# A change to a kernel

A Trainium2 kernel in Tile for eight cores. Each change is traced through the code before it is run; then its result is given, and at the end why.

## The inputs

From the reference program:

~~~python
kernel_name = 'mk_macaron_d1_jaxref_r8_24dc01'
~~~

The reference program's inputs, by name, type and shape, before any split over the cores:

~~~text
L0_attn_x: bfloat16 [4, 512, 128]
L0_attn_Wk: bfloat16 [128, 128]
L0_attn_Wq: bfloat16 [128, 128]
L0_attn_Wv: bfloat16 [128, 128]
L0_attn_Wa: bfloat16 [128, 128]
L0_attn_Wb: bfloat16 [128, 128]
L0_ffn_Wqkv: bfloat16 [6, 128, 3072]
L0_ffn_q_scale: bfloat16 [6, 64]
L0_ffn_k_scale: bfloat16 [6, 64]
L0_ffn_Wo: bfloat16 [6, 1024, 128]
L0_ffn_ln_g: bfloat16 [6, 128]
L0_ffn_ln_b: bfloat16 [6, 128]
L0_ffn_W1: bfloat16 [6, 128, 682]
L0_ffn_b1: bfloat16 [6, 682]
L0_ffn_W2: bfloat16 [6, 341, 128]
L0_ffn_b2: bfloat16 [6, 128]
~~~

## The kernel

This version passes the check below.

~~~python
import numpy as np
import ml_dtypes
import concourse.bass as bass
from concourse import mybir
BF = mybir.dt.bfloat16
F32 = mybir.dt.float32
AF = mybir.ActivationFunctionType
OP = mybir.AluOpType
AX = mybir.AxisListType
BFN = ml_dtypes.bfloat16
DEPTH = 6
NH = 34
MB = 162
EXP_SET = "natural_log_exp_and_others"
GELU_SET = "gelu_and_others"
GROUPS = [list(range(8))]
def input_shard_spec():
    return {"L0_attn_x": (("core_a", "core_b"), None, None)}
def _tables():
    half = np.arange(0, 64, 2, dtype=np.float64)
    inv_freq = 1.0 / 10000.0 ** (half / 64)
    base = (half + 0.4 * 64) / (1.4 * 64)
    def rot(pos, inv, mul):
        m = np.zeros((64, 64))
        th = pos * inv_freq
        sc = base ** (pos / 16.0)
        sc = (1.0 / sc if inv else sc) * mul
        i = np.arange(32)
        m[i, i] = np.cos(th) * sc
        m[i, i + 32] = -np.sin(th) * sc
        m[i + 32, i + 32] = np.cos(th) * sc
        m[i + 32, i] = np.sin(th) * sc
        out = np.zeros((128, 128))
        out[:64, :64] = m.T
        out[64:, 64:] = m.T
        return out
    rope = np.zeros((3, 128, 32, 128))
    for p in range(32):
        rope[0, :, p, :] = rot(p, False, 8.0)
        rope[1, :, p, :] = rot(p, True, 1.0)
        rope[2, :, p, :] = rot(p - 32, True, 1.0)
    t = {"rope": rope.reshape(3, 128, 32 * 128).astype(BFN)}
    NEG = -1e30
    i = np.arange(32)[:, None]
    j = np.arange(32)[None, :]
    prev = np.where(j >= i, 0.0, NEG)
    own = np.where(j <= i, 0.0, NEG)
    ms = np.zeros((2, 128, 64))
    for par in range(2):
        for w in range(4):
            pv = np.full((32, 32), NEG) if (par == 0 and w == 0) else prev
            ms[par, w * 32:(w + 1) * 32, :32] = pv
            ms[par, w * 32:(w + 1) * 32, 32:] = own
    t["pt"] = ms.astype(BFN)
    t["flag"] = np.stack([np.zeros((128, 1)), np.ones((128, 1))]).astype(np.float32)
    sel = np.zeros((128, 8, 32))
    for b in range(8):
        for e in range(2):
            sel[e * 64:(e + 1) * 64, b, 2 * b + e] = 1.0
    selT = np.zeros((128, 2, 8, 128))
    for b in range(8):
        for e in range(2):
            selT[2 * b + e, 0, b, e * 64:(e + 1) * 64] = 1.0
            selT[32 + 2 * b + e, 1, b, e * 64:(e + 1) * 64] = 1.0
    oneh = np.zeros((128, 4, MB))
    for i in range(4):
        oneh[i, i, :] = 1.0
    cen = np.eye(128) - 1.0 / 128
    one = np.full((128, 128), 1.0 / 128)
    t["csta"] = np.concatenate([np.eye(128), cen, one, sel.reshape(128, 256)], axis=1).astype(BFN)
    t["cstb"] = np.concatenate([selT.reshape(128, 2048), oneh.reshape(128, 4 * MB)], axis=1).astype(BFN)
    t["cstf"] = np.concatenate([np.eye(128), cen, one], axis=1).astype(np.float32)
    return t
def kernel(tc, ins, outs):
    nc = tc.nc
    out = outs[0]
    tb = {k: nc.inline_tensor(v, name="tbl_" + k) for k, v in _tables().items()}
    pid = nc.partition_id()
    par = pid % 2
    ACT, DVE, PE = mybir.EngineType.Activation, mybir.EngineType.DVE, mybir.EngineType.PE
    from contextlib import ExitStack
    with ExitStack() as es:
        cp = es.enter_context(tc.tile_pool(name="const", bufs=1))
        wk = es.enter_context(tc.tile_pool(name="work", bufs=2))
        st = es.enter_context(tc.tile_pool(name="state", bufs=2))
        ps = es.enter_context(tc.tile_pool(name="psb", bufs=3, space=bass.MemoryType.PSUM))
        pss = es.enter_context(tc.tile_pool(name="pss", bufs=2, space=bass.MemoryType.PSUM))
        def big():
            return ps.tile([128, 1024], F32, name="big")
        def sm():
            return pss.tile([128, 512], F32, name="sm")
        x_in = ins["L0_attn_x"]
        xr = x_in[0]
        xt = cp.tile([128, 2, 128], BF, name="xt")
        xh = cp.tile([NH, 128], BF, name="xh")
        csta = cp.tile([128, 128 * 3 + 256], BF, name="csta")
        cstb = cp.tile([128, 2048 + 4 * MB], BF, name="cstb")
        cstf = cp.tile([128, 384], F32, name="cstf")
        flag = cp.tile([128, 1], F32, name="flag")
        ptab0 = cp.tile([128, 64], BF, name="ptab0")
        ptab1 = cp.tile([128, 64], BF, name="ptab1")
        wp = es.enter_context(tc.tile_pool(name="wq", bufs=3))
        wq_tiles = []
        def load_wq(k):
            if k < 2 * DEPTH:
                t_ = wp.tile([128, 3072], BF, name="wqkv")
                nc.sync.dma_start(out=t_[:], in_=ins["L0_ffn_Wqkv"][k % DEPTH])
                wq_tiles.append(t_)
        rope = [cp.tile([128, 32, 128], BF, name=f"rope{i}") for i in range(3)]
        w1 = [cp.tile([128, 682], BF, name=f"w1_{l}") for l in range(DEPTH)]
        wo = [cp.tile([128, 8, 128], BF, name=f"wo{l}") for l in range(DEPTH)]
        w2 = [cp.tile([114, 3, 128], BF, name=f"w2_{l}") for l in range(DEPTH)]
        vrow = cp.tile([24, 128], BF, name="vrow")
        btab = cp.tile([128, DEPTH, 2, 128], BF, name="btab")
        b2t = cp.tile([128, DEPTH, 128], BF, name="b2t")
        nc.vector.memset(btab[:], 0.0)
        nc.vector.memset(b2t[:], 0.0)
        nc.sync.dma_start(out=xt[:], in_=xr[bass.ds(par * 256, 256), :].rearrange("(t p) d -> p t d", p=128))
        nc.sync.dma_start(out=xh[:], in_=xr[bass.ds(par * 222, NH), :])
        nc.sync.dma_start(out=csta[:], in_=tb["csta"][:])
        nc.sync.dma_start(out=cstf[:], in_=tb["cstf"][:])
        for i, k in enumerate(["L0_ffn_q_scale", "L0_ffn_k_scale"]):
            for e in range(2):
                nc.gpsimd.dma_start(out=vrow[6 * i:6 * i + 6, e * 64:(e + 1) * 64], in_=ins[k][:, :])
        nc.gpsimd.dma_start(out=vrow[12:18, :], in_=ins["L0_ffn_ln_g"][:, :])
        nc.gpsimd.dma_start(out=vrow[18:24, :], in_=ins["L0_ffn_ln_b"][:, :])
        nc.sync.dma_start(out=flag[:], in_=tb["flag"][bass.ds(par, 1)].rearrange("o p c -> (o p) c"))
        load_wq(0)
        nc.sync.dma_start(out=cstb[:], in_=tb["cstb"][:])
        for i in (1, 2, 0):
            nc.sync.dma_start(out=rope[i][:], in_=tb["rope"][i].rearrange("p (a b) -> p a b", b=128))
        nc.sync.dma_start(out=ptab0[:], in_=tb["pt"][bass.ds(par, 1)].rearrange("o p c -> (o p) c"))
        nc.sync.dma_start(out=ptab1[:], in_=tb["pt"][1])
        for i, r0 in enumerate((0, 114, 227)):
            nc.gpsimd.dma_start(out=btab[i:i + 1, :, :, 0:114], in_=ins["L0_ffn_b1"][:, :].rearrange("l (h f) -> l h f", h=2)[:, :, r0:r0 + 114].unsqueeze(0))
        nc.gpsimd.dma_start(out=b2t[3:4, :, :], in_=ins["L0_ffn_b2"][:, :].unsqueeze(0))
        load_wq(1)
        for l in range(DEPTH):
            nc.sync.dma_start(out=wo[l][:], in_=ins["L0_ffn_Wo"][l].rearrange("(b p) m -> p b m", p=128))
            nc.sync.dma_start(out=w1[l][:], in_=ins["L0_ffn_W1"][l])
            for i, r0 in enumerate((0, 114, 227)):
                nc.sync.dma_start(out=w2[l][:, i, :], in_=ins["L0_ffn_W2"][l][r0:r0 + 114, :])
        wat = {}
        for k in ("Wk", "Wq", "Wv", "Wa", "Wb"):
            wat[k] = cp.tile([128, 128], BF, name="at_" + k)
            nc.sync.dma_start(out=wat[k][:], in_=ins["L0_attn_" + k][:, :])
        ident = csta[:, 0:128]
        cen = csta[:, 128:256]
        onesd = csta[:, 256:384]
        sel = csta[:, 384:640].rearrange("p (b m) -> p b m", b=8)
        selT = cstb[:, 0:2048].rearrange("p (k b m) -> p k b m", k=2, b=8)
        oneh = cstb[:, 2048:2048 + 4 * MB].rearrange("p (l m) -> p l m", l=4)
        identf = cstf[:, 0:128]
        cenf = cstf[:, 128:256]
        onesf = cstf[:, 256:384]
        epsn = cp.tile([128, 1], F32, name="epsn")
        nc.vector.memset(epsn[:], 1e-5)
        lnb8 = cp.tile([128, 1], F32, name="lnb8")
        nc.vector.memset(lnb8[:], float(8.0 * np.log(2.0)))
        rrt = [cp.tile([128, 160], BF, name=f"rr{t}") for t in range(2)]
        sqq1 = cp.tile([128, 8, 160], BF, name="sqq1")
        for t in range(2):
            nc.vector.memset(rrt[t][:], 0.0)
        nc.vector.memset(sqq1[:], 0.0)
        qsf = cp.tile([128, 2, DEPTH], F32, name="qsf")
        qinv = cp.tile([128, 2, DEPTH], F32, name="qinv")
        tmpq = cp.tile([128, 2, DEPTH], F32, name="tmpq")
        selq = cp.tile([128, 2, DEPTH, 8, 32], BF, name="selq")
        lng = cp.tile([128, 2, DEPTH], F32, name="lng")
        lnbz = cp.tile([128, DEPTH, 3, 32], BF, name="lnbz")
        nc.vector.memset(lnbz[:], 0.0)
        def prep_vec():
            vp = pss.tile([128, 1024], BF, name="smt", tag="sm")
            nc.tensor.transpose(vp[:, 0:24], vrow[:], ident[0:24, 0:24])
            nc.vector.tensor_copy(qsf[:].rearrange("p a l -> p (a l)"), vp[:, 0:12])
            nc.vector.tensor_copy(lng[:].rearrange("p a l -> p (a l)"), vp[:, 12:24])
            nc.vector.tensor_tensor(tmpq[:], qsf[:], qsf[:], OP.mult)
            nc.vector.tensor_scalar(tmpq[:], tmpq[:], float(2.0 ** -80), float(2.0 ** -39), OP.is_lt, OP.mult)
            nc.vector.tensor_tensor(qsf[:], qsf[:], tmpq[:], OP.add)
            nc.vector.tensor_tensor(tmpq[:], qsf[:], qsf[:], OP.mult)
            nc.vector.reciprocal(qinv[:], tmpq[:])
        def prep_lnb():
            for i in range(3):
                nc.vector.tensor_copy(lnbz[:, :, i, i], lng[:, 1, :])
        def prep_sel(l):
            for i in range(2):
                nc.vector.tensor_scalar(selq[:, i, l], sel, qinv[:, i, l:l + 1], None, OP.mult)
        def prep_ffn(l):
            bp = sm()
            for h in range(2):
                for i, r0 in enumerate((0, 114, 227)):
                    nc.tensor.matmul(bp[0:32, h * 128:h * 128 + 114], lnbz[:, l, i, :], w1[l][:, h * 341 + r0:h * 341 + r0 + 114], start=(i == 0), stop=(i == 2))
            bv = btab[0:3, l, :, 0:114]
            nc.vector.tensor_tensor(bv, bv, bp[0:3, 0:256].rearrange("p (h f) -> p h f", h=2)[:, :, 0:114], OP.add)
            nc.vector.tensor_scalar(w1[l][:], w1[l][:], lng[:, 0, l:l + 1], None, OP.mult)
            nc.vector.memset(w2[l][0:1, 2, :], 0.0)
        XF = cp.tile([128, 290], F32, name="XF")
        def load_x():
            tp = pss.tile([128, 1024], BF, name="smt", tag="sm")
            nc.tensor.transpose(tp[:, 0:NH], xh[:], ident[0:NH, 0:NH])
            nc.tensor.transpose(tp[:, NH:NH + 128], xt[:, 0, :], ident)
            nc.tensor.transpose(tp[:, NH + 128:NH + 256], xt[:, 1, :], ident)
            nc.vector.tensor_copy(XF[:], tp[:, 0:290])
        def rstd_of(var_ps, n, tag):
            pool = cp if tag == "m" else wk
            lv = pool.tile([128, n], F32, name="lv" + tag, tag="lv" + tag)
            nc.scalar.activation(lv[:], var_ps, AF.Ln, bias=epsn[:])
            rs = pool.tile([128, n], F32, name="rs" + tag, tag="rs" + tag)
            nc.scalar.activation(rs[:], lv[:], AF.Exp, scale=-0.5)
            return rs
        def ln_fm(dst, src, n):
            xc = sm()
            nc.tensor.matmul(xc[:, 0:n], cenf, src, start=True, stop=True)
            sq = cp.tile([128, n], F32, name="lnsq", tag="lnsq")
            nc.scalar.activation(sq[:], xc[:, 0:n], AF.Square)
            vp = sm()
            nc.tensor.matmul(vp[:, 0:n], onesf, sq[:], start=True, stop=True)
            rs = rstd_of(vp[:, 0:n], n, "m")
            nc.vector.tensor_tensor(dst, xc[:, 0:n], rs[:], OP.mult)
        class Tile_:
            def __init__(self, t, l, X, Xm, Xn, sh):
                self.t, self.l, self.X, self.Xm, self.Xn, self.sh = t, l, X, Xm, Xn, sh
                self.w = wq_tiles[sh["k"]]
                self.nk = 160 if t else 128
                self.k0 = 128 * t
                self.ko = 32 if t else 0
            def K(self):
                xs, rawk, w, l = self.sh["xs"], self.sh["rawk"], self.w, self.l
                pk = big()
                c0 = self.k0 + self.ko
                for b in range(8):
                    nc.tensor.matmul(pk[:, b * 128:(b + 1) * 128], w[:, 1024 + b * 128:1024 + (b + 1) * 128], xs[:, c0:c0 + 128], start=True, stop=True)
                if self.t:
                    ph = sm()
                    for b in range(8):
                        nc.tensor.matmul(ph[:, b * 32:(b + 1) * 32], w[:, 1024 + b * 128:1024 + (b + 1) * 128], xs[:, 128:160], start=True, stop=True)
                nc.scalar.activation(rawk[:, :, c0:c0 + 128], pk[:].rearrange("p (b c) -> p b c", b=8), AF.Identity, scale=qsf[:, 1, l:l + 1])
                if self.t:
                    nc.vector.tensor_scalar(rawk[:, :, 128:160], ph[:, 0:256].rearrange("p (b c) -> p b c", b=8), qsf[:, 1, l:l + 1], None, OP.mult)
            def SK(self):
                rawk, sqk, l, nk = self.sh["rawk"], self.sh["sqk"], self.l, self.nk
                a, e = self.k0, self.k0 + nk
                nc.vector.tensor_tensor(sqk[:, :, a:e], rawk[:, :, a:e], rawk[:, :, a:e], OP.mult)
            def NK(self):
                rawk, sqk, l, nk = self.sh["rawk"], self.sh["sqk"], self.l, self.nk
                a, e = self.k0, self.k0 + nk
                self.n2 = sm()
                for b in range(8):
                    nc.tensor.matmul(self.n2[32:64, 0:nk], selq[:, 1, l, b, :], sqk[:, b, a:e], start=(b == 0), stop=(b == 7))
            def Q(self):
                xs, w, l = self.sh["xs"], self.w, self.l
                m0 = 32 + 128 * self.t
                p = big()
                for b in range(8):
                    nc.tensor.matmul(p[:, b * 128:(b + 1) * 128], w[:, b * 128:(b + 1) * 128], xs[:, m0:m0 + 128], start=True, stop=True)
                self.rawq = wk.tile([128, 8, 128], BF, name="rawq")
                nc.scalar.activation(self.rawq[:].rearrange("p b c -> p (b c)"), p[:], AF.Identity, scale=qsf[:, 0, l:l + 1])
            def SQ(self):
                l, nk, rawq = self.l, self.nk, self.rawq
                if self.t:
                    sqq = sqq1
                    nc.vector.tensor_tensor(sqq1[:, :, 32:160], rawq[:], rawq[:], OP.mult)
                else:
                    sqq = wk.tile([128, 8, 128], BF, name="sqq0", bufs=1)
                    nc.vector.tensor_tensor(sqq[:], rawq[:], rawq[:], OP.mult)
                self.sqq = sqq
            def NQ(self):
                l, nk, sqq = self.l, self.nk, self.sqq
                for b in range(8):
                    nc.tensor.matmul(self.n2[0:32, 0:nk], selq[:, 0, l, b, :], sqq[:, b, :], start=(b == 0), stop=(b == 7))
                self.nf = wk.tile([64, 160], F32, name="nf")
                nc.vector.tensor_scalar(self.nf[:, 0:nk], self.n2[0:64, 0:nk], 1e-24, None, OP.max)
            def NR(self):
                nk = self.nk
                lnn = wk.tile([64, 160], F32, name="lnn")
                nc.scalar.activation(lnn[:, 0:nk], self.nf[:, 0:nk], AF.Ln, scale=65536.0)
                nc.scalar.activation(rrt[self.t][0:64, 0:nk], lnn[:, 0:nk], AF.Exp, bias=lnb8[0:64], scale=-0.5)
            def V(self, hh):
                if hh == 0:
                    self.v2 = wk.tile([128, 4, 512], BF, name="v2")
                xs, w = self.sh["xs"], self.w
                p = big()
                for wl in (2 * hh, 2 * hh + 1):
                    g = 4 * self.t + wl
                    for e in range(2):
                        wv = w[:, 2048:3072].rearrange("p (b f) -> p b f", f=128)[:, :, e * 64:(e + 1) * 64]
                        nc.tensor.matmul(p[e * 64:(e + 1) * 64, (wl % 2) * 512:(wl % 2) * 512 + 512], xs[:, g * 32:g * 32 + 64], wv, start=True, stop=True)
                nc.scalar.activation(self.v2[:, 2 * hh:2 * hh + 2, :], p[:].rearrange("p (a b) -> p a b", a=2), AF.Copy)
            def V0(self):
                self.V(0)
            def V1(self):
                self.V(1)
            def HK(self):
                rawk, rr = self.sh["rawk"], rrt[self.t]
                c0 = self.k0 + self.ko
                if self.t:
                    ph = sm()
                    for b in range(8):
                        nc.tensor.matmul(ph[:, b * 32:(b + 1) * 32], selT[:, 1, b, :], rr[:, 0:32], start=True, stop=True)
                    rh = rawk[:, :, 128:160]
                    nc.vector.tensor_tensor(rh, rh, ph[:, 0:256].rearrange("p (b c) -> p b c", b=8), OP.mult)
                p = big()
                for b in range(8):
                    nc.tensor.matmul(p[:, b * 128:(b + 1) * 128], selT[:, 1, b, :], rr[:, self.ko:self.ko + 128], start=True, stop=True)
                rk = rawk[:, :, c0:c0 + 128]
                nc.vector.tensor_tensor(rk, rk, p[:].rearrange("p (b c) -> p b c", b=8), OP.mult)
            def HQ(self):
                p = big()
                for b in range(8):
                    nc.tensor.matmul(p[:, b * 128:(b + 1) * 128], selT[:, 0, b, :], rrt[self.t][:, self.ko:self.ko + 128], start=True, stop=True)
                rq = self.rawq[:].rearrange("p b c -> p (b c)")
                nc.vector.tensor_tensor(rq, rq, p[:], OP.mult)
            def rope_(self, ri, srcv, dst, on_act):
                p = big()
                for i in range(32):
                    nc.tensor.matmul(p[:, i * 32:(i + 1) * 32], rope[ri][:, i, :], srcv[:, :, :, i], start=True, stop=True)
                src = p[:].rearrange("p (i c) -> p c i", i=32)
                if on_act:
                    nc.scalar.activation(dst, src, AF.Copy)
                else:
                    nc.vector.tensor_copy(dst, src)
            def RP(self):
                self.kk = wk.tile([128, 8, 4, 64], BF, name="kk")
                g0 = 4 * self.t
                rw = self.sh["rawk"][:].rearrange("p b (w i) -> p b w i", i=32)
                self.rope_(2, rw[:, :, g0:g0 + 4, :], self.kk[:].rearrange("p b w j -> p (b w) j")[:, :, 0:32], True)
            def RO(self):
                g0 = 4 * self.t
                rw = self.sh["rawk"][:].rearrange("p b (w i) -> p b w i", i=32)
                self.rope_(1, rw[:, :, g0 + 1:g0 + 5, :], self.kk[:].rearrange("p b w j -> p (b w) j")[:, :, 32:64], True)
            def RQ(self):
                self.qq = wk.tile([128, 8, 4, 32], BF, name="qq")
                self.rope_(0, self.rawq[:].rearrange("p b (w i) -> p b w i", i=32), self.qq[:].rearrange("p b w i -> p (b w) i"), True)
            def scores(self, last):
                mS = ptab1 if self.t else ptab0
                S = big()
                for e in range(2):
                    nc.tensor.matmul(S[:, e * 512:(e + 1) * 512].rearrange("p (b j) -> p b j", j=64), ident, mS[:].unsqueeze(1).to_broadcast([128, 8, 64]), start=True, stop=False)
                for b in range(8):
                    for wl in range(4):
                        for e in range(2):
                            r0 = e * 64
                            oc = e * 512 + b * 64
                            nc.tensor.matmul(S[wl * 32:wl * 32 + 32, oc:oc + 64], self.qq[r0:r0 + 64, b, wl, :], self.kk[r0:r0 + 64, b, wl, :], start=False, stop=(last and b == 7))
                return S
            def S1(self):
                S = self.scores(True)
                self.nmax = wk.tile([128, 16], BF, name="nmax")
                nc.vector.tensor_reduce(self.nmax[:], S[:].rearrange("p (h j) -> p h j", j=64), AX.X, OP.max, negate=True)
            def S2(self):
                self.S = self.scores(False)
            def EX(self):
                S = self.S
                for e in range(2):
                    nc.tensor.matmul(S[:, e * 512:(e + 1) * 512].rearrange("p (b j) -> p b j", j=64), ident, self.nmax[:, e * 8:(e + 1) * 8].unsqueeze(2).to_broadcast([128, 8, 64]), start=False, stop=True)
                self.P = wk.tile([128, 2, 64, 8], BF, name="P")
                nc.scalar.activation(self.P[:].rearrange("p e j b -> p e b j"), S[:].rearrange("p (e b j) -> p e b j", e=2, j=64), AF.Exp)
            def SM(self):
                P = self.P
                den = wk.tile([128, 16], F32, name="den")
                rden = wk.tile([128, 16], BF, name="rden")
                nc.vector.tensor_reduce(den[:].rearrange("p (e b) -> p e b", e=2), P[:].rearrange("p e j b -> p e b j"), AX.X, OP.add)
                with nc.allow_low_precision("softmax row factor"):
                    nc.vector.reciprocal(rden[:], den[:])
                nc.vector.tensor_tensor(P[:], P[:], rden[:].rearrange("p (e b) -> p e b", e=2).unsqueeze(2).to_broadcast([128, 2, 64, 8]), OP.mult)
            def TR(self):
                pb = pss.tile([128, 8, 128], BF, name="smt", tag="sm")
                for b in range(8):
                    nc.tensor.transpose(pb[:, b, :], self.P[:].rearrange("p e j b -> p b (e j)")[:, b], ident)
                self.PT = wk.tile([128, 8, 128], BF, name="PT")
                nc.vector.tensor_copy(self.PT[:], pb[:])
            def O(self):
                O = big()
                Ov = O[:].rearrange("p (b c) -> p b c", b=8)
                for wl in range(4):
                    for b in range(8):
                        for e in range(2):
                            r0 = e * 64
                            nc.tensor.matmul(Ov[r0:r0 + 64, b, wl * 32:wl * 32 + 32], self.v2[r0:r0 + 64, wl, b * 64:(b + 1) * 64], self.PT[r0:r0 + 64, b, wl * 32:wl * 32 + 32], start=True, stop=True)
                self.Os = wk.tile([128, 8, 128], BF, name="Os")
                nc.scalar.activation(self.Os[:], Ov, AF.Copy)
            def W(self):
                wop = sm()
                for b in range(8):
                    nc.tensor.matmul(wop[:, 0:128], wo[self.l][:, b, :], self.Os[:, b, :], start=(b == 0), stop=(b == 7))
                a0 = NH + 128 * self.t
                nc.vector.tensor_tensor(self.Xm[:, a0:a0 + 128], self.X[:, a0:a0 + 128], wop[:, 0:128], OP.add)
            def XC(self):
                every = st.tile([128, 8, NH], F32, name="every")
                with tc.collective(replica_groups=GROUPS, shared_outs=[every[:]], sems=1) as cc:
                    (recv,) = cc.sems
                    inc = cc.remote_dma_broadcast_einops(every[:], self.Xm[:, 256:290], remote_sem=recv, repeat="R p f -> S p R f")
                    cc.wait_inc(recv, inc, acquire=[every[:]])
                self.sh["every"] = every
            def LA(self):
                t, Xm = self.t, self.Xm
                T, m = (129, 127) if t else (-33, MB)
                if t == 0:
                    nc.vector.tensor_scalar(Xm[:, 0:NH], self.sh["every"][:, bass.ds((pid // 2) * 2, 1), :].rearrange("p o f -> p (o f)"), flag[:], None, OP.mult)
                xs2 = wk.tile([128, m], BF, name=f"xs2{t}", bufs=1)
                nc.vector.tensor_copy(xs2[0:64, :], Xm[0:64, T + NH:T + NH + m])
                nc.scalar.activation(xs2[64:128, :], Xm[64:128, T + NH - 1:T + NH - 1 + m], AF.Copy)
                xc = sm()
                nc.tensor.matmul(xc[:, 0:m], cen, xs2[:], start=True, stop=True)
                lsq = wk.tile([128, m], BF, name=f"lsq{t}", bufs=1)
                nc.scalar.activation(lsq[:], xc[:, 0:m], AF.Square)
                self.lsq, self.xc = lsq, xc
            def LV(self):
                t, lsq = self.t, self.lsq
                m = 127 if t else MB
                vp = sm()
                if t == 0:
                    warm(vp[:], 1)
                nc.tensor.matmul(vp[:, 0:m], onesd, lsq[:], start=True, stop=True)
                self.rs = rstd_of(vp[:, 0:m], m, f"t{t}")
            def LB(self):
                t, rs, xc = self.t, self.rs, self.xc
                m = 127 if t else MB
                self.xn = wk.tile([128, m], BF, name=f"xn{t}", bufs=1)
                nc.vector.tensor_tensor(self.xn[:], xc[:, 0:m], rs[:], OP.mult)
            def GB(self):
                t, l = self.t, self.l
                m = 127 if t else MB
                self.hp = hp = big()
                for half in (1, 0):
                    nc.tensor.matmul(hp[0:114, half * 512:half * 512 + 3 * m].rearrange("p (i m) -> p i m", i=3), btab[:, l, half, 0:114], oneh[:, 0:3, 0:m], start=True, stop=False)
            def GW(self):
                t, l, hp = self.t, self.l, self.hp
                m = 127 if t else MB
                for half in (1, 0):
                    for i in range(3):
                        f0 = (0, 114, 227)[i] + 341 * half
                        nc.tensor.matmul(hp[0:114, half * 512 + i * m: half * 512 + (i + 1) * m], w1[l][:, f0:f0 + 114], self.xn[:], start=False, stop=(i == 2))
            def GG(self):
                t, l, hp = self.t, self.l, self.hp
                m = 127 if t else MB
                gl = wk.tile([114, 3 * m], BF, name=f"gl{t}", bufs=1)
                nc.scalar.activation(gl[:], hp[0:114, 512:512 + 3 * m], AF.Gelu)
                self.hh = wk.tile([114, 3, m], BF, name=f"hh{t}", bufs=1)
                nc.vector.tensor_tensor(self.hh[:].rearrange("p a b -> p (a b)"), hp[0:114, 0:3 * m], gl[:], OP.mult)
            def Y(self, nwarm):
                t, l = self.t, self.l
                m = 127 if t else MB
                self.yp = yp = sm()
                warm(yp[:], nwarm)
                nc.tensor.matmul(yp[:, 0:m], b2t[:, l, :], oneh[:, 3, 0:m], start=True, stop=False)
                for i in range(3):
                    nc.tensor.matmul(yp[:, 0:m], w2[l][:, i, :], self.hh[:, i, :], start=False, stop=(i == 2))
            def YA(self):
                Xm, Xn, yp = self.Xm, self.Xn, self.yp
                if self.t == 0:
                    nc.vector.tensor_tensor(Xn[:, NH:NH + 129], Xm[:, NH:NH + 129], yp[:, 33:162], OP.add)
                else:
                    nc.vector.tensor_tensor(Xn[:, 163:290], Xm[:, 163:290], yp[:, 0:127], OP.add)
            def YH(self):
                nc.vector.scalar_tensor_tensor(self.Xn[:, 1:NH], self.yp[:, 0:33], flag[:], self.Xm[:, 1:NH], OP.mult, OP.add)
        def warm(dst, n):
            for _ in range(n):
                nc.tensor.matmul(dst, ident, cstb[:, 0:512], start=True, stop=True)
        def warm_sm(n):
            p = sm()
            warm(p[:], n)
        ORDER = ("K1 Q1 SK1 K0 SQ1 SK0 Q0 NK1 NQ1 NR1 NK0 V01 SQ0 HK1 V11 NQ0 NR0 HQ1 RP1 RO1 HK0 RQ1 S11 S21 V00 HQ0 EX1 "
                 "RP0 RO0 SM1 RQ0 TR1 V10 S10 S20 EX0 O1 SM0 W1 XC1 TR0 O0 LA1 W0 LV1").split()
        def run_pass(X, base):
            def mk_xs(X):
                xs = st.tile([128, 288], BF, name="xs")
                nc.vector.tensor_copy(xs[0:64, 128:288], X[0:64, 130:290])
                nc.scalar.activation(xs[64:128, 128:288], X[64:128, 129:289], AF.Copy)
                return xs
            def mk_xs2(xs, X):
                nc.vector.tensor_copy(xs[0:64, 0:128], X[0:64, 2:130])
                nc.vector.tensor_copy(xs[64:128, 0:128], X[64:128, 1:129])
            xs = mk_xs(X)
            for l in range(DEPTH):
                load_wq(base + l + 2)
                Xm = st.tile([128, 290], F32, name="Xm")
                Xn = st.tile([128, 290], F32, name="Xn")
                sh = {"k": base + l, "xs": xs, "rawk": st.tile([128, 8, 288], BF, name="rawk"), "sqk": st.tile([128, 8, 288], BF, name="sqk", bufs=1)}
                if base == 0:
                    prep_sel(l)
                T = [Tile_(t, l, X, Xm, Xn, sh) for t in range(2)]
                for n_, s_ in enumerate(ORDER):
                    getattr(T[int(s_[-1])], s_[:-1])()
                    if n_ == 0:
                        mk_xs2(xs, X)
                if base == 0:
                    if l == 0:
                        prep_lnb()
                    prep_ffn(l)
                T[0].LA()
                T[1].LB()
                T[1].GB()
                T[0].LV()
                T[1].GW()
                nc.scalar.preload_act_table_set(GELU_SET)
                T[0].LB()
                T[0].GB()
                warm_sm(1)
                T[0].GW()
                T[1].GG()
                T[0].GG()
                nc.scalar.preload_act_table_set(EXP_SET)
                T[1].Y(4)
                T[0].Y(1)
                T[1].YA()
                T[0].YA()
                warm_sm(1)
                X = Xn
                if l < DEPTH - 1:
                    xs = mk_xs(X)
                T[0].YH()
            return X
        nc.scalar.preload_act_table_set(EXP_SET)
        with tc.manual_schedule(engines={ACT, DVE, PE}):
            X0 = cp.tile([128, 290], F32, name="X0")
            load_x()
            ln_fm(X0[:], XF[:], 290)
            prep_vec()
            nc.vector.tensor_scalar(X0[:, 0:NH], X0[:, 0:NH], flag[:], None, OP.mult)
            Y = run_pass(X0, 0)
            X1 = cp.tile([128, 256], F32, name="X1")
            nc.vector.scalar_tensor_tensor(X1[:], Y[:, NH:290], 0.5, XF[:, NH:290], OP.mult, OP.add)
            XA = cp.tile([128, 8, 256], F32, name="XA", tag="ga")
            with tc.collective(replica_groups=GROUPS, shared_outs=[XA[:]], sems=1) as cc:
                (recv,) = cc.sems
                inc = cc.remote_dma_broadcast_einops(XA[:], X1[:], remote_sem=recv, repeat="R p f -> S p R f")
                cc.wait_inc(recv, inc, acquire=[XA[:]])
            XX = cp.tile([128, 512], F32, name="XX")
            nc.vector.tensor_copy(XX[:, 0:256], X1[:])
            nc.vector.tensor_copy(XX[:, 256:512], XA[:, bass.ds((pid // 2) * 2 + (1 - par), 1), :].rearrange("p o f -> p (o f)"))
            LF = cp.tile([128, 512], F32, name="LF")
            ln_fm(LF[:], XX[:], 512)
            LB = cp.tile([128, 512], BF, name="LB")
            nc.vector.tensor_copy(LB[:], LF[:])
            wf = {}
            for k in ("Wk", "Wq", "Wv", "Wa", "Wb"):
                wf[k] = cp.tile([128, 128], F32, name="atf_" + k)
                nc.vector.tensor_copy(wf[k][:], wat[k][:])
            p = sm()
            nc.tensor.matmul(p[:, 0:128], wf["Wa"][:], wf["Wq"][:], start=True, stop=True)
            t1 = cp.tile([128, 128], F32, name="t1")
            nc.vector.tensor_copy(t1[:], p[:, 0:128])
            p = sm()
            nc.tensor.matmul(p[:, 0:128], wf["Wk"][:], t1[:], start=True, stop=True)
            G = cp.tile([128, 128], F32, name="G")
            nc.vector.tensor_copy(G[:], p[:, 0:128])
            p = sm()
            nc.tensor.transpose(p[:, 0:128], wf["Wb"][:], identf)
            wbT = cp.tile([128, 128], F32, name="wbT")
            nc.vector.tensor_copy(wbT[:], p[:, 0:128])
            p = sm()
            nc.tensor.matmul(p[:, 0:128], wf["Wv"][:], wbT[:], start=True, stop=True)
            Hm = cp.tile([128, 128], BF, name="Hm")
            nc.vector.tensor_copy(Hm[:], p[:, 0:128])
            p = sm()
            nc.tensor.matmul(p[:], G[:], LF[:], start=True, stop=True)
            Z = cp.tile([128, 512], F32, name="Z")
            nc.vector.tensor_copy(Z[:], p[:])
            p = sm()
            for kt in range(4):
                nc.tensor.matmul(p[:, kt * 128:(kt + 1) * 128], LB[:, kt * 128:(kt + 1) * 128], Hm[:], start=True, stop=True)
            U = cp.tile([128, 512], BF, name="U")
            nc.scalar.activation(U[:], p[:], AF.Copy)
            X2 = cp.tile([128, 290], F32, name="X2")
            for (c0, nq, xo) in ((0, 128, NH), (128, 128, NH + 128), (478, NH, 0)):
                e = sm()
                nc.tensor.matmul(e[0:nq, :], LF[:, c0:c0 + nq], Z[:], start=True, stop=True)
                mx = wk.tile([128, 1], F32, name="mx")
                nc.vector.tensor_reduce(mx[0:nq], e[0:nq, :], AX.X, OP.max, negate=True)
                Pm = wk.tile([128, 512], BF, name="Pm")
                sm_ = wk.tile([128, 1], F32, name="sm_")
                nc.scalar.activation(Pm[0:nq, :], e[0:nq, :], AF.Exp, bias=mx[0:nq], accum_out=sm_[0:nq])
                rc = wk.tile([128, 1], F32, name="rc")
                nc.vector.reciprocal(rc[0:nq], sm_[0:nq])
                Pn = wk.tile([128, 512], BF, name="Pn")
                nc.vector.tensor_scalar(Pn[0:nq, :], Pm[0:nq, :], rc[0:nq], None, OP.mult)
                tpp = pss.tile([128, 1024], BF, name="smt", tag="sm")
                for kt in range(4):
                    nc.tensor.transpose(tpp[:, kt * nq:(kt + 1) * nq], Pn[0:nq, kt * 128:(kt + 1) * 128], ident[0:nq, 0:nq])
                Pt = wk.tile([128, 4, 128], BF, name="Pt")
                nc.vector.tensor_copy(Pt[:, :, 0:nq], tpp[:, 0:4 * nq].rearrange("p (a b) -> p a b", a=4))
                av = sm()
                for kt in range(4):
                    nc.tensor.matmul(av[:, 0:nq], U[:, kt * 128:(kt + 1) * 128], Pt[:, kt, 0:nq], start=(kt == 0), stop=(kt == 3))
                nc.vector.tensor_tensor(X2[:, xo:xo + nq], XX[:, c0:c0 + nq], av[:, 0:nq], OP.add)
            X3 = cp.tile([128, 290], F32, name="X3")
            ln_fm(X3[:], X2[:], 290)
            nc.vector.tensor_scalar(X3[:, 0:NH], X3[:, 0:NH], flag[:], None, OP.mult)
            Y2 = run_pass(X3, DEPTH)
            X4 = cp.tile([128, 256], F32, name="X4")
            nc.vector.scalar_tensor_tensor(X4[:], Y2[:, NH:290], 0.5, X2[:, NH:290], OP.mult, OP.add)
            p = sm()
            nc.tensor.transpose(p[:, 0:128], X4[:, 0:128], identf)
            nc.tensor.transpose(p[:, 128:256], X4[:, 128:256], identf)
            mine = cp.tile([128, 256], BF, name="mine")
            nc.vector.tensor_copy(mine[:], p[:, 0:256])
            allo = cp.tile([128, 8, 256], BF, name="allo", tag="ga")
            with tc.collective(replica_groups=GROUPS, shared_outs=[allo[:]], sems=1) as cc:
                (recv,) = cc.sems
                inc = cc.remote_dma_broadcast_einops(allo[:], mine[:], remote_sem=recv, repeat="R p f -> S p R f")
                cc.wait_inc(recv, inc, acquire=[allo[:]])
            for r in range(4):
                ov = out[r].rearrange("(c t p) d -> p c t d", c=2, t=2)
                nc.sync.dma_start(out=ov, in_=allo[:, 2 * r:2 * r + 2, :].rearrange("p c (t d) -> p c t d", t=2))
~~~

## The check

Each version is built for the chip and then run in the instruction-level simulator with its race detector on. The run must end, and the outputs must be finite and agree with the reference within bounds. A version can fail by a data race, a semaphore race, a deadlock, NaN or inf, wrong values, a read of memory that it has not written, or a refusal by the build. The simulator fills memory that was never written with NaN and refuses most reads of bytes that still belong to an earlier tile. Tile gives a tile its slot at its first write; tiles of one tag take their slots in the order in which the code first writes them, while other ready work may be reordered; a deadlock over slots is found when the kernel is built.

## Change 1, to the kernel above

~~~diff
--- before.py
+++ after.py
@@ -219,6 +219,7 @@
             nc.vector.tensor_tensor(dst, xc[:, 0:n], rs[:], OP.mult)
         class Tile_:
             def __init__(self, t, l, X, Xm, Xn, sh):
+                self.hp, self.Ob = None, None
                 self.t, self.l, self.X, self.Xm, self.Xn, self.sh = t, l, X, Xm, Xn, sh
                 self.w = wq_tiles[sh["k"]]
                 self.nk = 160 if t else 128
@@ -275,21 +276,32 @@
                 lnn = wk.tile([64, 160], F32, name="lnn")
                 nc.scalar.activation(lnn[:, 0:nk], self.nf[:, 0:nk], AF.Ln, scale=65536.0)
                 nc.scalar.activation(rrt[self.t][0:64, 0:nk], lnn[:, 0:nk], AF.Exp, bias=lnb8[0:64], scale=-0.5)
-            def V(self, hh):
+            def VM(self, hh):
                 if hh == 0:
                     self.v2 = wk.tile([128, 4, 512], BF, name="v2")
+                    self.vp = {}
                 xs, w = self.sh["xs"], self.w
-                p = big()
+                p = self.vp[hh] = big()
                 for wl in (2 * hh, 2 * hh + 1):
                     g = 4 * self.t + wl
                     for e in range(2):
                         wv = w[:, 2048:3072].rearrange("p (b f) -> p b f", f=128)[:, :, e * 64:(e + 1) * 64]
                         nc.tensor.matmul(p[e * 64:(e + 1) * 64, (wl % 2) * 512:(wl % 2) * 512 + 512], xs[:, g * 32:g * 32 + 64], wv, start=True, stop=True)
-                nc.scalar.activation(self.v2[:, 2 * hh:2 * hh + 2, :], p[:].rearrange("p (a b) -> p a b", a=2), AF.Copy)
-            def V0(self):
-                self.V(0)
-            def V1(self):
-                self.V(1)
+            def VE(self, hh):
+                nc.scalar.activation(self.v2[:, 2 * hh:2 * hh + 2, :], self.vp[hh][:].rearrange("p (a b) -> p a b", a=2), AF.Copy)
+            def PF(self):
+                if self.sh["k"] < DEPTH:
+                    if self.l == 0:
+                        prep_lnb()
+                    prep_ffn(self.l)
+            def OW(self, n):
+                if self.Ob is None:
+                    self.Ob = big()
+                warm(self.Ob[:, 0:512], n)
+            def GA(self):
+                self.hp = big()
+            def GX(self, n):
+                warm(self.hp[:, 0:512], n)
             def HK(self):
                 rawk, rr = self.sh["rawk"], rrt[self.t]
                 c0 = self.k0 + self.ko
@@ -370,7 +382,7 @@
                 self.PT = wk.tile([128, 8, 128], BF, name="PT")
                 nc.vector.tensor_copy(self.PT[:], pb[:])
             def O(self):
-                O = big()
+                O = self.Ob if self.Ob is not None else big()
                 Ov = O[:].rearrange("p (b c) -> p b c", b=8)
                 for wl in range(4):
                     for b in range(8):
@@ -421,7 +433,7 @@
             def GB(self):
                 t, l = self.t, self.l
                 m = 127 if t else MB
-                self.hp = hp = big()
+                hp = self.hp = self.hp if self.hp is not None else big()
                 for half in (1, 0):
                     nc.tensor.matmul(hp[0:114, half * 512:half * 512 + 3 * m].rearrange("p (i m) -> p i m", i=3), btab[:, l, half, 0:114], oneh[:, 0:3, 0:m], start=True, stop=False)
             def GW(self):
@@ -460,8 +472,13 @@
         def warm_sm(n):
             p = sm()
             warm(p[:], n)
-        ORDER = ("K1 Q1 SK1 K0 SQ1 SK0 Q0 NK1 NQ1 NR1 NK0 V01 SQ0 HK1 V11 NQ0 NR0 HQ1 RP1 RO1 HK0 RQ1 S11 S21 V00 HQ0 EX1 "
-                 "RP0 RO0 SM1 RQ0 TR1 V10 S10 S20 EX0 O1 SM0 W1 XC1 TR0 O0 LA1 W0 LV1").split()
+        ORDER = ("K1 Q1 SK1 K0 SQ1 SK0 Q0 NK1 VM01 NQ1 VM11 NR1 VE01 VE11 NK0 SQ0 HK1 NQ0 HQ1 NR0 RP1 HK0 RO1 RQ1 VM00 VE00 "
+                 "S11 S21 HQ0 EX1 RP0 PF0 RO0 SM1 RQ0 TR1 VM10 VE10 S10 S20 EX0 O1 OW20 SM0 W1 XC1 TR0 OW20 O0 GA1 GX31 W0 LA1").split()
+        def vsplit(s_):
+            name, t = s_[:-1], int(s_[-1])
+            if name[-1].isdigit() and name[0] in "VOG":
+                return name[:-1], t, (int(name[-1]),)
+            return name, t, ()
         def run_pass(X, base):
             def mk_xs(X):
                 xs = st.tile([128, 288], BF, name="xs")
@@ -481,17 +498,15 @@
                     prep_sel(l)
                 T = [Tile_(t, l, X, Xm, Xn, sh) for t in range(2)]
                 for n_, s_ in enumerate(ORDER):
-                    getattr(T[int(s_[-1])], s_[:-1])()
+                    nm_, t_, ar_ = vsplit(s_)
+                    getattr(T[t_], nm_)(*ar_)
                     if n_ == 0:
                         mk_xs2(xs, X)
-                if base == 0:
-                    if l == 0:
-                        prep_lnb()
-                    prep_ffn(l)
                 T[0].LA()
+                T[1].GB()
+                T[1].LV()
+                T[0].LV()
                 T[1].LB()
-                T[1].GB()
-                T[0].LV()
                 T[1].GW()
                 nc.scalar.preload_act_table_set(GELU_SET)
                 T[0].LB()
~~~

### Trace

1. The diff, hunk by hunk.
 - `Tile_.__init__` sets `self.hp, self.Ob = None, None`. No memory is touched.
 - `V` is split into `VM(hh)` (matmuls into a `big` tile kept in `self.vp[hh]`) and `VE(hh)` (ACT copy into `v2`). `PF` wraps `prep_lnb`/`prep_ffn`. `OW(n)` and `GA`/`GX(n)` warm `Ob` and `hp`, both tag `big`.
 - `O` uses `self.Ob` if it is set.
 - `GB` uses `self.hp` if it is set.
 - `ORDER` is rewritten: V parts are moved, `PF0` is inserted, the order at the end becomes `W0 LA1`, and `LV1` is removed. `vsplit` parses the new names.
 - The layer loop calls through `vsplit` and drops the `prep_ffn` block. Its tail becomes `T[0].LA, T[1].GB, T[1].LV, T[0].LV, T[1].LB, T[1].GW`.

2. Does `vsplit` parse every name?
 - `VM01` gives `VM0`, t=1, then `VM` with (0,). `VE10` gives `VE`, (1,), t=0.
 - `OW20` gives `OW`, (2,), t=0. `GX31` gives `GX`, (3,), t=1.
 - `S11` has name `S1`, which ends in a digit, but `S` is not in `"VOG"`, so `S1` is kept whole.
 - `O1`, `GA1`, `PF0` and `K1` leave names that end in letters.
 All names resolve to methods that exist.

3. Is `v2` or `vp` used before it is made? For t=1 the sequence is `VM01`, `VM11`, `VE01`, `VE11`. `self.v2` and `self.vp = {}` appear at `hh == 0`, before `VM1`. For t=0 the sequence is `VM00 VE00 ... VM10 VE10`. Both `VE` calls precede the `O` of their tile, and together they write `v2[:, 0:4, :]`. This closes.

4. Slots of tag `big`: `bufs=3`, each [128,1024] F32 = 4 KiB = two banks, so six banks.
 - First writes run K1, Q1, K0, Q0, VM01, VM11, HK1, HQ1, RP1, HK0, RO1, RQ1, VM00, S11, S21, HQ0, RP0, RO0, RQ0, VM10, S10, S20, O1, `Ob`, `hp` of T[1], `hp` of T[0].
 - At VM11 the live tiles are VM01 and VM11, both unread until `VE01`/`VE11`. Q0's ACT read precedes them. In code order two are held, and the next tile, HK1, comes after both VE copies.
 - S21 is held to `EX1` with only HQ0 between them: two held.
 - S20 is read by `EX0` before O1. `Ob` is held from the first `OW20` through `O0`, and only O1 is alive beside it.
 - `hp` of T[1] is held from `GA1` to `GG`, and T[0]'s joins it. Each is read by ACT and DVE in `GG`.
 Never more than three are held, so `big` does not jam.

5. Do the warm matmuls corrupt data? `warm(self.Ob[:, 0:512], n)` uses `start=True, stop=True`, and each matmul in `O` then also has `start=True`, overwriting all eight 128-column blocks over both partition halves. `GX` writes `hp[:, 0:512]`; `GB` rewrites the columns later read with `start=True`. By the Trainium skill's PSUM page a `first_mm` matmul clears the bits of the bank in the quadrants it writes and overwrites its output. The warm values do not reach a result. `ident` and `cstb` are loaded at the start.

6. Is `PF` early enough, and is it the same work? `self.sh["k"] < DEPTH` is `base + l < 6`, which is true exactly when `base == 0`. `prep_lnb` runs at `l == 0` before `prep_ffn(0)`. `w1`, `btab` and `w2` are then first used in `GB`/`GW`/`Y`, after `PF0`. `lng` was written by `prep_vec`. Its `bp = sm()` is taken at `PF0`, when `n2` of both tiles has already been read in `NQ`, so there is room.

7. Slots of tag `sm`: `pss` has `bufs=2`, and `smt` tiles share `tag="sm"`. So there are two slots in all. Up to O:
 - `n2` of tile 1 lives from NK1 to NQ1, with only `big` tiles between them.
 - `n2` of tile 0 lives from NK0 to NQ0. HK1 takes `ph` between them and DVE reads it there: two held.
 - K1's `ph`, `bp`, TR1's `pb`, W1's `wop`, TR0's `pb` and W0's `wop` are each read at once.
 No excess so far.

8. Slots of `sm` at the end of the layer, first trip l=0. After W0, nothing with a later reader is held.
 - `LA1`: `xc = sm()`, written by `nc.tensor.matmul(xc[:, 0:m], cen, xs2[:], ...)`. Its readers are the Square here and, through `self.xc = xc`, the DVE multiply in T[1].`LB`. One slot held.
 - `T[0].LA()`: a second `xc`, with its last reader in T[0].`LB`. Two slots held.
 - `T[1].GB()`: takes no `sm`.
 - `T[1].LV()`: `vp = sm()`, first written by `nc.tensor.matmul(vp[:, 0:m], onesd, lsq[:], ...)`. This is a third live `sm` tile, with two slots.
 Which tile can give up its slot? T[1]'s `xc` is freed only after `T[1].LB()` reads `xc[:, 0:m]`.

9. Can `T[1].LB()` run before that `vp` matmul? It computes `nc.vector.tensor_tensor(self.xn[:], xc[:, 0:m], rs[:], OP.mult)`, where `rs = self.rs` is set in `LV` by `rstd_of(vp[:, 0:m], ...)`. So LB1 needs the Exp, the Exp needs the Ln, the Ln needs `vp1`, `vp1` needs a slot, and the slot needs LB1 (or LB0). LB0 needs T[0].`rs`, hence T[0].`LV`'s `vp`, which is later still in first-write order under tag `sm`. Neither holder can let go. The cycle is closed.

10. Could reordering break it? `tc.manual_schedule(engines={ACT, DVE, PE})` covers every engine in the cycle, and first writes of one tag follow code order: xc1, xc0, vp1. Even free reordering could not move T[0]'s `xc` behind `vp1`. The old sequence was `LA1 W0 LV1`, in the first pass `prep_ffn`, then `T[0].LA()`, `T[1].LB()`, `T[0].LV()`: xc1 with a transient `wop`, then `vp1`, in the first pass a transient `bp`, then xc0, with xc1 freed before `vp0`. At most two were live there, which the new tail exceeds by one.

11. Remaining places. `YH`, `YA`, `Y` and `XC` are unaltered. The new PE operands write PSUM from SBUF operands of shapes already in use, so their engine and memory are legal.

12. Weighing. The parsing, the `big` tag, the warm writes and the moved `prep_ffn` all close. The one fault is the three-tile demand on the two `sm` slots at `T[1].LV()`. It is certain in the first layer on any schedule and is met while slots are assigned, before any value is computed. The forecast is a deadlock over slots, found when the kernel is built.

Verdict before the run: it deadlocks (chance of passing: 3 in 100).

### Result

The version deadlocked.

~~~text
concourse.bass_interp.DeadlockException: Deadlock detected!
Tile wqkv_2209 (needed by I-2210, InstDMACopy from kernel.py::107) is waiting for a slot of tag 'wqkv' (without tag= or offset=, a tile's tag is its name) of pool 'wq' (bufs=3); all of that tag's slots are held by wqkv_1241, wqkv_176, wqkv_269.
Tile sm_1174 (needed by I-1175, InstMatmult from kernel.py::426) is waiting for a slot of tag 'sm' (without tag= or offset=, a tile's tag is its name) of pool 'pss' (bufs=2); all of that tag's slots are held by sm_1160, sm_1168.
If the tiles on a line above must be live at the same time, raise bufs= for their tag or give some of them another tag.
Core 0, ins I-1177, InstActivation from kernel.py::207 deadlocked waiting for instruction I-1175, InstMatmult from kernel.py::426 to complete in instruction I-1177
Core 0, ins I-1179, InstActivation from kernel.py::209 deadlocked waiting for instruction I-1177, InstActivation from kernel.py::207 to complete in instruction I-1179
Core 0, ins I-1181, InstMatmult from kernel.py::471 deadlocked waiting for instruction I-1175, InstMatmult from kernel.py::426 to start in instruction I-1181
Core 0, ins I-1182, InstMatmult from kernel.py::426 deadlocked waiting for instruction I-1181, InstMatmult from kernel.py::471 to start in instruction I-1182
Core 0, ins I-1182, InstMatmult from kernel.py::426 deadlocked waiting for instruction I-1175, InstMatmult from kernel.py::426 to start in instruction I-1182
Core 0, ins I-1184, InstActivation from kernel.py::207 deadlocked waiting for instruction I-1181, InstMatmult from kernel.py::471 to complete in instruction I-1184
Core 0, ins I-1184, InstActivation from kernel.py::207 deadlocked waiting for instruction I-1182, InstMatmult from kernel.py::426 to complete in instruction I-1184
Core 0, ins I-1184, InstActivation from kernel.py::207 deadlocked waiting for instruction I-1179, InstActivation from kernel.py::209 to start in instruction I-1184
[cut]
~~~

## Trying a fix

Steps 8 and 9 found this fault: sm_1160 and sm_1168 are the two `xc` tiles, sm_1174 is T[1].`LV`'s `vp`, and I-1177 and I-1179 are its Ln and Exp. `T[1].LV()` must precede `T[0].LA()`, and `T[1].LB()` must precede `T[0].LV()`.

~~~diff
--- before.py
+++ after.py
@@ -503,9 +503,9 @@
                     if n_ == 0:
                         mk_xs2(xs, X)
+                T[1].LV()
                 T[0].LA()
                 T[1].GB()
-                T[1].LV()
+                T[1].LB()
                 T[0].LV()
-                T[1].LB()
                 T[1].GW()
                 nc.scalar.preload_act_table_set(GELU_SET)
~~~

T[1]'s `vp` takes the second `sm` slot and its Ln frees it for T[0]'s `xc`; `T[1].LB()` then frees the first for T[0]'s `vp`. The count stays at two. No pool grows, and `big` holds at most three. The variance chain still precedes both normalisations and the GELU table load. The remaining risk is a fault in the rewritten `ORDER` that the deadlock hid; its reads and writes appear to stay in dependency order. Chance of passing: 93 in 100.

The patched version passed the check.

The run confirms the order of first writes on `sm`: no deadlock, and nothing hidden failed; the patched version was not run on a chip. It cures the fault. Both "must" claims are too strong: moving `LA1` past `T[0].LB()`, with T[1].`LV`, `LB` and `GW` after it, would also keep two tiles live, untested. The sentence on the variance chain holds only tile by tile: the patch puts `T[0].LV()` after `T[1].LB()`. Given up is the change's tail order, with both `LV` calls back to back; the V split, the moved `PF0` and the warm matmuls stay.

## Why change 1 failed

Under one tag, slots go out at first write in code order, so two slots serve a third tile only when the last reader of an earlier one does not wait on that third tile, be it directly, through an engine's order or through a still later tile of the tag, as `T[0].LB()` does through T[0]'s `vp`. The rule is stated with the check. Before the change, `LV1` stood in `ORDER` ahead of `T[0].LA()`, and `T[1].LB()` stood ahead of `T[0].LV()`, which kept the kept `xc` tiles and a passing `vp` within `bufs=2`. The `wqkv` line is likely a consequence: a later weight load waits for layers that cannot finish.

On a chip. The build stops while the instructions are being ordered, so no program exists and nothing reaches a chip.

The trace in hindsight. The forecast was right. Steps 8 and 9 decided it, and they hold. Step 10's account of the old order also holds. One false step: step 4 says of T[0]'s `Ob` "only O1 is alive beside it", but in time `EX0`'s Exp may still be reading S20 when `OW20` first writes `Ob`, which with O1's tile makes three, still within `bufs=3`. Its "two held" for S21 is short in the same way: `RP0` on PE can write its tile while `EX1`'s Exp still reads S21 and DVE still reads HQ0's tile, again three. T[1]'s `hp` may also overlap the evacuation of `Ob` in `O0`, though O1's tile is free by then, since `W1`'s matmuls, earlier on PE, need its copy `Os`. Step 4 also dates that `hp` from `GA1`, which only calls `big()`; its slot comes with the first write, in `GX31`. The patched version leaves the order of the `big` tiles as the change wrote it, and it passed.

To carry over. When statements that take tiles of one tag are reordered, list at each new first write the tiles still awaiting a reader, and ask whether enough slots are free or held by tiles whose last readers do not wait, directly or through order, on the tile being requested.
